# A change to a kernel

A Trainium2 kernel in raw Bass. Each change is traced through the code before it is run; then its result is given, and at the end why.

## The kernel

This version passes the check below. Parts that the changes do not touch are left out, as marked.

~~~python
from contextlib import ExitStack
import concourse.bass as bass
from concourse import mybir
F32 = mybir.dt.float32
BF16 = mybir.dt.bfloat16
I32 = mybir.dt.int32
U32 = mybir.dt.uint32
U16 = mybir.dt.uint16
ALU = mybir.AluOpType
ACT = mybir.ActivationFunctionType
AX_X = mybir.AxisListType.X
RMAX = bass.bass_isa.ReduceOp.max
P = 128
HEADS = 4
HS = 32
PLANES = 4
RING = 5
BIG = 1.0e30
LAYERS = 3
SPREAD = 60.0
COUNT = 256.0
OWN = 7
CLIPPED = 3
SKEW = 6
E_HI = 22026.465794806718
def build(nc, x, src, dst, q_w, k_w, v_w, gat_w, att_src, att_dst, gat_b, out):
    N, D = x.shape
    E = src.shape[0]
    DH = D // HEADS
    NB = -(-N // P)
    NR = NB * P
    FB = 5
    FC = FB * P
    NFC = NB // FB
    CH = 448
    NCH = -(-N // CH)
    NC = NCH * CH
    TAIL = N - (NB - 1) * P
    EP = 125
    ET = E // EP
    SET = 4
    SETS = ET // SET
    EARLY = 16
    EARLY_SETS = EARLY * sum(range(PLANES)) // SET
    INTO = [SETS - EARLY_SETS + EARLY * (PLANES - 1 - q) for q in range(PLANES)]
    CELLS = NR * NR
    HC = HEADS * HS + 2 * HEADS
    STEPS = NB // FB * NB
    AW = 400
    NA = NR // AW
    UR = 10
    ZN = CELLS // P // NR
    assert EP * ET == E and SETS % 4 == 0 and EARLY_SETS % 4 == 0 and SET == PLANES and sum(INTO) == ET and NB % RING == 0 and CELLS + EP < 2 ** 24
    with ExitStack() as ctx:
        def sb(name, shape, dt, span=ctx):
            return span.enter_context(nc.sbuf_tensor(name, shape, dt))
        def stage():
            return ExitStack()
        def psum(name, shape):
            return ctx.enter_context(nc.psum_tensor(name, shape, F32))
        def sem(name):
            return ctx.enter_context(nc.semaphore(name))
        plane = [nc.dram_tensor(f"plane{i}", (CELLS + P, 1), U16).ap() for i in range(PLANES)]
        plane_v = [a[0:CELLS, :].rearrange("(b p f) o -> b p (f o)", p=P, f=NR) for a in plane]
        counts = nc.dram_tensor("counts", (NR, NR), F32).ap()
        parts_q = nc.dram_tensor("parts_q", (P, 2, HEADS, NR), BF16).ap()
        parts_k = nc.dram_tensor("parts_k", (P, 2, HEADS, NR), BF16).ap()
        ROWS_Q, ROWS_K = ((0, 0, 1, 1), (0, 2, 1, 2)), ((0, 1, 0, 1), (2, 0, 2, 1))
        counts16 = nc.dram_tensor("counts16", (NR, NR), BF16).ap()
        ident = sb("ident", [P, P], F32)
        ident16 = sb("ident16", [P, P], BF16)
        den_sel = sb("den_sel", [P, P], F32)
        ones = sb("ones", [P, P], F32)
        zero16 = sb("zero16", [P, 512], BF16)
        feat_x1 = sb("feat_x1", [P, 2 * NR], F32)
        featT = feat_x1[:, 0:NR]
        x1 = feat_x1[:, NR:].rearrange("p (b f) -> p b f", f=P)
        outT = sb("outT", [P, NR], F32)
        total = outT[:, 0:NB * HEADS * (DH + 1)].rearrange("p (b h f) -> p b h f", h=HEADS, f=DH + 1)
        v_sb = sb("v_sb", [P, NB, P], F32)
        h_sb = v_sb
        sums0 = v_sb
        square = outT[:, 0:NB * D].rearrange("p (b f) -> p b f", f=D)
        w_gat = sb("w_gat", [P, P], F32)
        w_gatT = sb("w_gatT", [P, P], F32)
        att_blk = sb("att_blk", [P, 2 * HEADS], F32)
        bias = sb("bias", [P, 1], F32)
        bias_row = sb("bias_row", [P, D], F32)
        eps = sb("eps", [P, 1], F32)
        w_cat = sb("w_cat", [P, HC], F32)
        wad = sb("wad", [P, HEADS, P], F32)
        logit = sb("logit", [P, NB, 2 * HEADS], F32)
        stat = sb("stat", [P, 4, NB], F32)
        step_max = sb("step_max", [P, RING], F32)
        extreme = sb("extreme", [P, 2 * HEADS + 1], F32)
        extremes = sb("extremes", [P, 2 * HEADS + 1], F32)
        spread = sb("spread", [P, HEADS + 2], F32)
        rden = sb("rden", [P, NB, HEADS], F32)
        minus10 = sb("minus10", [P, 1], F32)
        plus10 = sb("plus10", [P, 1], F32)
        route_f = sb("route_f", [1, 3], F32)
        route = sb("route", [1, 3], I32)
        early = ctx.enter_context(stage())
        x_sb = sb("x_sb", [P, NB, D], F32, early)
        with stage() as span:
            w_pad = sb("w_pad", [P, 3, P], F32, span)
            zeros = sb("zeros", [P, NR], U16, span)
            lower = sb("lower", [EP, EP], BF16, span)
            dump_i = sb("dump_i", [EP, 1], I32, span)
            dump = sb("dump", [EP, 1], F32, span)
            src_sb = sb("src_sb", [EP, ET], I32, span)
            dst_sb = sb("dst_sb", [EP, ET], I32, span)
            key = sb("key", [EP, ET], F32, span)
            keyd = sb("keyd", [EP, ET], F32, span)
            diag = sb("diag", [EP, 2, SET * EP], F32, span)
            same = sb("same", [EP, 2, SET * EP], BF16, span)
            earlier = sb("earlier", [EP, 2, SET * EP], BF16, span)
            n_earlier = sb("n_earlier", [EP, 2, SET], F32, span)
            kfirst = sb("kfirst", [EP, 2, SET], F32, span)
            cell = sb("cell", [EP, 4, SET], U32, span)
            addend = sb("addend", [EP, 4, SET], U16, span)
            piece = sb("piece", [P, 2, 3, NR], BF16, span)
            rest = sb("rest", [P, 2, AW], F32, span)
        with stage() as span:
            pl_in = sb("pl_in", [P, RING, PLANES, FC], U16, span)
            v_in = sb("v_in", [P, RING, P], F32, span)
            k_in = sb("k_in", [P, RING, 2, HEADS, P], BF16, span)
            q_first = sb("q_first", [P, HEADS, NR], BF16, span)[:]
            q_second = feat_x1[:].bitcast(BF16).rearrange("p (h n) -> p h n", h=HEADS)
            cnt = sb("cnt", [P, RING, FC], F32, span)
            cnt16 = sb("cnt16", [P, RING, FC], BF16, span)
            cntT = sb("cntT", [P, FB, RING * P], BF16, span)
            wts = sb("wts", [P, UR, FC], F32, span)
        early.close()
        with stage() as span:
            g_hold = sb("g_hold", [P, NB * P], F32, span)
            h_in = sb("h_in", [P, RING, P], F32, span)
            c_in = sb("c_in", [P, RING, CH], F32, span)
            as_in = sb("as_in", [P, RING, HEADS], F32, span)
            g_wts = sb("g_wts", [P, RING, HEADS * CH], F32, span)
            g_num = sb("g_num", [P, CH], F32, span)
            g_den = sb("g_den", [P, CH], F32, span)
            absent = sb("absent", [P, CH], F32, span)
            r_pl = sb("r_pl", [P, PLANES, FC], U16, span)
            r_cnt = sb("r_cnt", [P, FC], F32, span)
            r_out = sb("r_out", [P, FC], F32, span)
            run_max = sb("run_max", [P, HEADS * CH], F32, span)[:]
            all_max = sb("all_max", [P, HEADS * CH], F32, span)[:]
            m_row = sb("m_row", [P, HEADS * CH], F32, span)[:]
        with stage() as span:
            room = sb("room", [P, NB * HEADS * 2 * (DH + 1)], F32, span)
            terms = room[:].rearrange("p (a f) -> p a f", f=2 * (DH + 1))
            sums = room[:, 0:FB * 500].rearrange("p (d f) -> p d f", d=FB)
            x_next = room[:, 0:NB * P].rearrange("p (b f) -> p b f", f=P)
            y_sb = room[:, 0:NB * D].rearrange("p (b f) -> p b f", f=D)
            parts = sb("parts", [P, NB * HEADS, 3, 2 * (DH + 1)], BF16, span)
            neg_as = sb("neg_as", [P, NB, HEADS], F32, span)
            scale_s = sb("scale_s", [P, NB, HEADS, 2], F32, span)
            scale_d = sb("scale_d", [P, 2, NB, HEADS], F32, span)
            ad_row = sb("ad_row", [P, HEADS, NR], F32, span)
            c16 = sb("c16", [P, RING, FC], BF16, span)
            chosen = sb("chosen", [P, UR, FC], BF16, span)
        acc = psum("acc", [P, 8, 512])
        psS = acc[:, 0:4]
        psO = acc[:, 4]
        psP = acc[:, 5:7]
        psK = [acc[:, 4], acc[:, 7]]
        psD = acc[:, 7]
        psU = [acc[:, 0:2, 0:FC // 2], acc[:, 2:4, 0:FC // 2]]
        psV = acc[:, 4:8:2, 0:FC // 2]
        psT = acc[:, 5].bitcast(BF16)
        G4 = [(m, g, min(4, NB - g)) for m, g in enumerate(range(0, NB, 4))]
        G3 = [(m, g, min(3, NB - g)) for m, g in enumerate(range(0, NB, 3))]
        LPREP = 2 + 2 * len(G3)
        MAXOPS = 1 + NB * (1 + HEADS)
        s_init = sem("s_init")
        s_pool0 = sem("s_pool0")
        s_edges = sem("s_edges")
        s_x = sem("s_x")
        s_zero = [[sem(f"s_zero{i}{u}") for u in "ab"] for i in range(PLANES)]
        s_chain = sem("s_chain")
        s_diag = sem("s_diag")
        s_key = sem("s_key")
        s_keyrow = sem("s_keyrow")
        s_dup = sem("s_dup")
        s_cell = sem("s_cell")
        s_same = sem("s_same")
        s_landed = sem("s_landed")
        s_scat = [sem(f"s_scat{i}") for i in range(PLANES)]
        s_pm = sem("s_pm")
        s_pe = sem("s_pe")
        s_plane = [sem(f"s_plane{i}") for i in range(RING)]
        s_kv = [sem(f"s_kv{i}") for i in range(RING)]
        s_pair = sem("s_pair")
        s_cnt = sem("s_cnt")
        s_qc = sem("s_qc")
        s_qk = sem("s_qk")
        s_exp = sem("s_exp")
        s_clip = sem("s_clip")
        s_w = sem("s_w")
        s_wlast = sem("s_wlast")
        s_pv = sem("s_pv")
        s_tr = sem("s_tr")
        s_trev = sem("s_trev")
        s_store = sem("s_store")
        s_rsum, s_rpl, s_rop, s_rtr, s_rev, s_rst = (sem(n) for n in ("s_rsum", "s_rpl", "s_rop", "s_rtr", "s_rev", "s_rst"))
        s_proj = sem("s_proj")
        s_first = sem("s_first")
        s_second = sem("s_second")
        s_rest = sem("s_rest")
        s_piece = sem("s_piece")
        s_parts = sem("s_parts")
        s_read = sem("s_read")
        s_c16 = sem("s_c16")
        s_tot = sem("s_tot")
        s_num = sem("s_num")
        s_den = sem("s_den")
        s_res = sem("s_res")
        s_ep = sem("s_ep")
        s_b1 = sem("s_b1")
        s_b1e = sem("s_b1e")
        s_x1 = sem("s_x1")
        s_b2 = sem("s_b2")
        s_b2e = sem("s_b2e")
        s_lw = sem("s_lw")
        s_lp = sem("s_lp")
        s_lpe = sem("s_lpe")
        s_wad = sem("s_wad")
        s_ad = sem("s_ad")
        s_c = [sem(f"s_c{i}") for i in range(RING)]
        s_rm = sem("s_rm")
        s_amax = sem("s_amax")
        s_m = sem("s_m")
        s_z = sem("s_z")
        s_zm = sem("s_zm")
        s_ez = sem("s_ez")
        s_gw = sem("s_gw")
        s_gpv = sem("s_gpv")
        s_relu = sem("s_relu")
        s_layer = sem("s_layer")
        s_f = sem("s_f")
        s_fe = sem("s_fe")
        s_var = sem("s_var")
        s_std = sem("s_std")
        s_lay = sem("s_lay")
        s_lay2 = sem("s_lay2")
        s_own = sem("s_own")
        s_route = sem("s_route")
        s_ext = sem("s_ext")
        s_ar = sem("s_ar")
        s_sc = sem("s_sc")
        s_sce = sem("s_sce")
        s_term = sem("s_term")
        s_part = sem("s_part")
        s_low = sem("s_low")
        s_adr = sem("s_adr")
        s_adre = sem("s_adre")
        s_fc = [sem(f"s_fc{i}") for i in range(RING)]
        s_chosen = sem("s_chosen")
        s_sign = sem("s_sign")
        s_chlast = sem("s_chlast")
        s_head = sem("s_head")
        s_fsum = sem("s_fsum")
        s_comb = sem("s_comb")
        s_xn = sem("s_xn")
        s_xt = sem("s_xt")
        s_xte = sem("s_xte")
        s_stand = sem("s_stand")
        s_fin = sem("s_fin")
        s_out = sem("s_out")
        def heads(ap):
            return ap.rearrange("p (h c) -> p h c", h=HEADS)
        def stand(eng):
            eng.sem_inc(s_stand, 1)
        def one(ap):
            return ap.rearrange("p b f -> p (b f)")
        block = ctx.enter_context(nc.Block())
        @block.sync
        def _(sp):
            sp.dma_start(src_sb[:], src.rearrange("(p t) -> p t", p=EP)).then_inc(s_edges, 16)
            sp.dma_start(dst_sb[:], dst.rearrange("(p t) -> p t", p=EP)).then_inc(s_edges, 16)
            sp.wait_ge(s_init, 1)
            sp.dma_start(x_sb[:, 0:NB - 1, :], x[0:(NB - 1) * P, :].rearrange("(b p) d -> p b d", p=P)).then_inc(s_x, 16)
            sp.dma_start(x_sb[0:TAIL, NB - 1, :], x[(NB - 1) * P:N, :]).then_inc(s_x, 16)
            for j, w in enumerate((q_w, k_w, v_w)):
                sp.dma_start(heads(w_pad[0:D, j, :])[:, :, 0:DH], heads(w)).then_inc(s_x, 16)
            for i in range(PLANES):
                flat = plane[i][0:CELLS, :].rearrange("(p a f) o -> p a (f o)", p=P, a=ZN)
                for u in range(2):
                    sp.dma_start(flat[:, u, :], zeros[:]).then_inc(s_zero[i][u], 16)
                with sp.Fori(1, ZN // 2) as k:
                    for u in range(2):
                        sp.wait_ge(s_zero[i][u], 16 * k)
                        sp.dma_start(one(flat[:, bass.ds(2 * k + u, 1), :]), zeros[:]).then_inc(s_zero[i][u], 16)
                for a in range(ZN // 2 * 2, ZN):
                    sp.wait_ge(s_zero[i][a % 2], 16 * (a // 2))
                    sp.dma_start(flat[:, a, :], zeros[:]).then_inc(s_zero[i][a % 2], 16)
            for t, (rows_of, dest) in enumerate(((ROWS_Q, parts_q), (ROWS_K, parts_k))):
                sp.wait_ge(s_piece, (t + 1) * NA)
                for k in range(2):
                    for g in range(4):
                        for h in range(HEADS):
                            sp.dma_start(dest[g * HS:(g + 1) * HS, k, h, :], piece[h * HS:(h + 1) * HS, t, rows_of[k][g], :]
                                         ).then_inc(s_parts, 16)
            sp.wait_ge(s_parts, 16 * 64)
            for i in range(PLANES):
                sp.wait_ge(s_scat[i], 16 * INTO[i])
            sp.dma_start(q_first, parts_q[:, 0, :, :]).then_inc(s_qc, 16)
            sp.dma_start(q_second, parts_q[:, 1, :, :]).then_inc(s_qc, 16)
            with sp.Fori(0, NFC) as c:
                with sp.Fori(0, NB // RING) as i:
                    for j in range(RING):
                        n = c * NB + i * RING + j
                        blk = i * RING + j
                        sp.wait_ge(s_qk, HEADS * (n + 1))
                        sp.dma_start(k_in[:, j].rearrange("p k h f -> p (k h) f"),
                                     parts_k.rearrange("p k h n -> p (k h) n")[:, :, bass.ds(blk * P, P)]).then_inc(s_kv[j], 16)
                        sp.wait_ge(s_pv, HEADS * (n + 1))
                        sp.dma_start(v_in[:, j, :], one(v_sb[:, bass.ds(blk, 1), :])).then_inc(s_kv[j], 16)
                        sp.wait_ge(s_cnt, n + 1)
                        for q in range(PLANES):
                            sp.dma_start(pl_in[:, j, q, :],
                                         plane_v[q][bass.ds(blk, 1), :, bass.ds(c * FC, FC)].rearrange("b p f -> p (b f)")
                                         ).then_inc(s_plane[j], 16)
            sp.wait_ge(s_store, 16 * (STEPS // RING) + 16)
            with sp.Fori(0, LAYERS) as l:
                sp.wait_ge(s_b2e, len(G4))
                sp.wait_ge(s_layer, l + 1)
                for h in range(HEADS):
                    rows = slice(HS * h, HS * h + DH)
                    sp.dma_start(heads(w_gat[rows, :])[:, :, 0:DH],
                                 gat_w[bass.ds(l, 1), DH * h:DH * h + DH, :].rearrange("l k (h c) -> k (l h) c", h=HEADS)
                                 ).then_inc(s_lw, 16)
                    sp.dma_start(att_blk[rows, h:h + 1],
                                 att_src[bass.ds(l, 1), h:h + 1, :].rearrange("l h c -> c (l h)")).then_inc(s_lw, 16)
                    sp.dma_start(att_blk[rows, HEADS + h:HEADS + h + 1],
                                 att_dst[bass.ds(l, 1), h:h + 1, :].rearrange("l h c -> c (l h)")).then_inc(s_lw, 16)
                    sp.dma_start(bias[rows, :],
                                 gat_b[bass.ds(l, 1), DH * h:DH * h + DH].rearrange("l c -> c l")).then_inc(s_lw, 16)
                sp.dma_start(bias_row[:], gat_b[bass.ds(l, 1), :].partition_broadcast(P).rearrange("p l c -> p (l c)")).then_inc(s_lw, 16)
                sp.wait_ge(s_route, l + 1)
                stand(sp)
                general = sp.value_load(route[0:1, 0:1], min_val=0, max_val=1)
                g = sp.value_load(route[0:1, 1:2], min_val=0, max_val=LAYERS)
                f = sp.value_load(route[0:1, 2:3], min_val=0, max_val=LAYERS)
                with sp.If(general == 1):
                    with sp.Fori(0, NFC) as c:
                        with sp.Fori(0, NB) as b:
                            sp.wait_ge(s_rsum, g * STEPS + c * NB + b + 1)
                            for q in range(PLANES):
                                sp.dma_start(r_pl[:, q, :],
                                             plane_v[q][bass.ds(b, 1), :, bass.ds(c * FC, FC)].rearrange("b p f -> p (b f)")
                                             ).then_inc(s_rpl, 16)
                    sp.wait_ge(s_rst, 16 * (g + 1) * STEPS + 16)
                    stand(sp)
                    counts_v = counts.rearrange("(b p) f -> b p f", p=P)
                    def load(c, blk, j):
                        sp.dma_start(c_in[:, j, :], counts_v[bass.ds(blk, 1), :, bass.ds(c * CH, CH)]
                                     .rearrange("b p f -> p (b f)")).then_inc(s_c[j], 16)
                        sp.dma_start(h_in[:, j, :], one(h_sb[:, bass.ds(blk, 1), :])).then_inc(s_c[j], 16)
                        sp.dma_start(as_in[:, j, :], one(logit[:, bass.ds(blk, 1), 0:HEADS])).then_inc(s_c[j], 16)
                    with sp.Fori(0, NCH) as c:
                        t = g * NCH + c
                        sp.wait_ge(s_gpv, t * NB + RING)
                        for j in range(RING):
                            load(c, j, j)
                        with sp.Fori(1, NB // RING) as i:
                            for j in range(RING):
                                sp.wait_ge(s_rm, t * MAXOPS + 1 + (1 + HEADS) * (i * RING + j - RING + 1))
                                load(c, i * RING + j, j)
                        sp.wait_ge(s_rm, (t + 1) * MAXOPS)
                        stand(sp)
                        with sp.Fori(0, NB // RING) as i:
                            for j in range(RING):
                                sp.wait_ge(s_gpv, t * NB + i * RING + j + 1)
                                load(c, i * RING + j, j)
                with sp.Else():
                    counts16_v = counts16.rearrange("(b p) f -> b p f", p=P)
                    with sp.Fori(0, NFC) as c:
                        with sp.Fori(0, NFC) as i:
                            for j in range(RING):
                                n = (f * NFC + c) * NB + i * RING + j
                                sp.wait_ge(s_head, HEADS * n + HEADS)
                                sp.dma_start(c16[:, j, :], counts16_v[bass.ds(i * RING + j, 1), :, bass.ds(c * FC, FC)]
                                             .rearrange("b p f -> p (b f)")).then_inc(s_fc[j], 16)
            sp.wait_ge(s_fin, 1)
            sp.dma_start(out[0:(NB - 1) * P, :].rearrange("(b p) d -> p b d", p=P), y_sb[:, 0:NB - 1, :]).then_inc(s_out, 16)
            sp.dma_start(out[(NB - 1) * P:N, :], y_sb[0:TAIL, NB - 1, :]).then_inc(s_out, 16)
            sp.wait_ge(s_out, 32)
        @block.gpsimd
        def _(pool):
            nc.gpsimd.memset(ones[:], 1.0).then_inc(s_pool0, 1)
            nc.gpsimd.memset(den_sel[:], 0.0).then_inc(s_pool0, 1)
            pool.wait_ge(s_pool0, 2)
            nc.gpsimd.affine_select(out=ident[:], in_=ones[:], compare_op=ALU.is_equal, fill=0.0, base=0,
                                    pattern=[[-1, P]], channel_multiplier=1).then_inc(s_pool0, 1)
            nc.gpsimd.affine_select(out=heads(den_sel[:]), in_=heads(den_sel[:]), compare_op=ALU.not_equal, fill=1.0,
                                    base=-DH, pattern=[[-HS, HEADS], [0, HS]], channel_multiplier=1).then_inc(s_pool0, 1)
            nc.gpsimd.affine_select(out=lower[:], in_=ones[0:EP, 0:EP], compare_op=ALU.is_gt, fill=0.0, base=0,
                                    pattern=[[-1, EP]], channel_multiplier=1).then_inc(s_pool0, 1)
            nc.gpsimd.affine_select(out=ident16[:], in_=ones[:], compare_op=ALU.is_equal, fill=0.0, base=0,
                                    pattern=[[-1, P]], channel_multiplier=1).then_inc(s_pool0, 1)
            nc.gpsimd.iota(dump_i[:], [[0, 1]], base=CELLS, channel_multiplier=1).then_inc(s_pool0, 1)
            pool.sem_inc(s_amax, 1)
            pool.sem_inc(s_comb, 1)
            def scatter_set(g, slot, into):
                pool.wait_ge(s_cell, g + 1)
                for k, (q, before) in enumerate(into):
                    if not isinstance(before, int) or before > 0:
                        pool.wait_ge(s_scat[q], 16 * before)
                    stand(pool)
                    nc.gpsimd.indirect_dma_start(plane[q], bass.IndirectOffsetOnAxis(cell[:, slot, k:k + 1], 0),
                                                 addend[:, slot, k:k + 1], None, compute_op=ALU.add).then_inc(s_scat[q], 16)
                pool.sem_inc(s_landed, 1)
            def cleared(q):
                for u in range(2):
                    pool.wait_ge(s_zero[q][u], 16 * ((ZN + 1 - u) // 2))
            pool.sem_inc(s_landed, 3)
            order = [q for planes in range(1, PLANES) for r in range(EARLY) for q in range(planes)]
            for g in range(EARLY_SETS):
                into = []
                for t in range(g * SET, (g + 1) * SET):
                    q, before = order[t], order[:t].count(order[t])
                    if before == 0:
                        cleared(q)
                    into.append((q, before))
                scatter_set(g, g % 4, into)
            cleared(PLANES - 1)
            scatter_set(EARLY_SETS, 0, [(q, INTO[q] - (SETS - EARLY_SETS)) for q in range(PLANES)])
            for g in range(1, 4):
                scatter_set(EARLY_SETS + g, g, [(q, INTO[q] - (SETS - EARLY_SETS) + g) for q in range(PLANES)])
            with pool.Fori(EARLY_SETS // 4 + 1, SETS // 4) as i:
                for slot in range(4):
                    g = i * 4 + slot
                    scatter_set(g, slot, [(q, g + (INTO[q] - SETS)) for q in range(PLANES)])
            with pool.Fori(0, STEPS // RING) as i:
                for j in range(RING):
                    n = i * RING + j
                    for h in range(CLIPPED):
                        pool.wait_ge(s_cnt, n + 1 + RING)
                        pool.wait_ge(s_exp, n * HEADS + h + 1)
                        stand(pool)
                        w = wts[:, (j * HEADS + h) % UR, :]
                        nc.gpsimd.tensor_tensor(w, w, cnt[:, j, :], ALU.mult).then_inc(s_w, 1)
            with pool.Fori(0, LAYERS) as l:
                pool.wait_ge(s_ext, l + 1)
                stand(pool)
                nc.gpsimd.partition_all_reduce(extremes[:], extreme[:], P, RMAX).then_inc(s_ar, 1)
                pool.wait_ge(s_route, l + 1)
                stand(pool)
                general = pool.value_load(route[0:1, 0:1], min_val=0, max_val=1)
                g = pool.value_load(route[0:1, 1:2], min_val=0, max_val=LAYERS)
                f = pool.value_load(route[0:1, 2:3], min_val=0, max_val=LAYERS)
                with pool.If(general == 1):
                    with pool.Fori(0, NCH) as c:
                        pool.wait_ge(s_rm, (g * NCH + c + 1) * MAXOPS)
                        stand(pool)
                        nc.gpsimd.partition_all_reduce(all_max, run_max, P, RMAX).then_inc(s_amax, 1)
                with pool.Else():
                    W = DH + 1
                    s4 = sums[:, :, 0:HEADS * 4 * W].rearrange("p d (h f) -> p d h f", h=HEADS)
                    both, low = s4[:, :, :, 0:2 * W], s4[:, :, :, W:2 * W]
                    def mask(t, i, j):
                        n = (t * (NB // RING) + i) * RING + j
                        pool.wait_ge(s_sign, 2 * n + 2)
                        pool.wait_ge(s_fc[j], 16 * (t * (NB // RING) + i + 1))
                        stand(pool)
                        o = chosen[:, (j * HEADS + HEADS - 1) % UR, :]
                        nc.gpsimd.tensor_tensor(o, o, c16[:, j, :], ALU.mult).then_inc(s_chlast, 1)
                    def combine(c, k):
                        t = f * NFC + c
                        if k == 0:
                            pool.wait_ge(s_fsum, (t + 1) * FB + 1)
                        else:
                            pool.wait_ge(s_comb, 4 * t + k + 1)
                        stand(pool)
                        if k == 0:
                            last = nc.gpsimd.tensor_tensor(both, both, s4[:, :, :, 2 * W:4 * W], ALU.add)
                        elif k == 1:
                            last = nc.gpsimd.tensor_tensor(
                                low, sums[:, :, HEADS * 4 * W:HEADS * 5 * W].rearrange("p d (h f) -> p d h f", h=HEADS),
                                low, ALU.subtract)
# ... lines 483 to 490 left out
                    def chunk(c, before):
                        t = f * NFC + c
                        for j in range(RING):
                            mask(t, 0, j)
                            if before and j >= 1:
                                combine(c - 1, j - 1)
                        with pool.Fori(1, NB // RING) as i:
                            for j in range(RING):
                                mask(t, i, j)
# ... lines 500 to 505 left out
        def _(pe):
# ... lines 507 to 516 left out
            def bank(m):
                if m >= 2:
                    pe.wait_ge(s_pe, m - 1)
                return psP[:, m % 2, :]
# ... lines 521 to 534 left out
            for t in range(2):
                with pe.Fori(0, NA // 4) as i:
                    for u in range(4):
                        pe.wait_ge(s_rest, t * NA + i * 4 + u + 1)
                        nc.tensor.matmul(psS[:, u, 0:AW], w_pad[0:D, t, :], featT[0:D, bass.ds((i * 4 + u) * AW, AW)],
                                         start=True, stop=True).then_inc(s_proj, 1)
            with pe.Fori(0, SETS // 2) as i:
# ... lines 542 to 546 left out
            def scores(c, n, j, h, k):
# ... lines 548 to 553 left out
                for half in range(2):
                    for t, q in enumerate((q_first, q_second)):
                        last = nc.tensor.matmul(psU[h % 2][:, half, :], k_in[:, j, t, h, :],
                                                q[:, h, bass.ds(c * FC + half * (FC // 2), FC // 2)],
                                                start=(t == 0), stop=(t == 1))
                last.then_inc(s_qk, 1)
            def transposes(n, j):
                pe.wait_ge(s_c16, n + 1)
                pe.wait_ge(s_trev, n + 1)
                for d in range(FB):
                    last = nc.tensor.transpose(psT[:, d * P:(d + 1) * P], cnt16[:, j, d * P:(d + 1) * P], ident16[:])
                last.then_inc(s_tr, 1)
            def sums(n, j, h):
                if h == HEADS - 1:
                    pe.wait_ge(s_wlast, n + 1)
                else:
                    pe.wait_ge(s_w, CLIPPED * n + h + 1)
                for half in range(2):
                    last = nc.tensor.matmul(psV[HS * h:HS * h + HS, half, :], v_in[:, j, HS * h:HS * h + HS],
                                            wts[:, (j * HEADS + h) % UR, half * (FC // 2):(half + 1) * (FC // 2)],
                                            start=False, stop=False, skip_group_check=True)
                last.then_inc(s_pv, 1)
            def clear_sums():
                nc.tensor.matmul(psO[:, 0:CH], zero16[:, 0:P], zero16[:, 0:CH],
                                 start=True, stop=False, skip_group_check=True)
            def spread_den():
                nc.tensor.matmul(psD[:, 0:CH], den_sel[:], num[:], start=True, stop=True).then_inc(s_den, 1)
            def step(c, i, j, last):
                n = c * NB + i * RING + j
                for h in range(HEADS):
                    more, hh = divmod(h + SKEW, HEADS)
                    if not (last and j + more >= RING):
                        scores(c + (j + more) // RING if isinstance(i, int) else c, n + more, (j + more) % RING, hh,
                               c * (NB // RING) + i + (j + more) // RING)
                    if h == 0:
                        transposes(n, j)
                    sums(n, j, h)
            def chunk(c, last):
                pe.wait_ge(s_tot, c + 1)
                for half in range(2):
                    nc.tensor.matmul(psV[:, half, :], zero16[:, 0:P], zero16[:, 0:FC // 2], start=True, stop=False,
                                     skip_group_check=True)
                with pe.Fori(0, NB // RING - 1) as i:
                    for j in range(RING):
                        step(c, i, j, False)
                for j in range(RING):
                    step(c, NB // RING - 1, j, last)
            pe.wait_ge(s_qc, 32)
            for u in range(SKEW):
                scores(0, u // HEADS, u // HEADS, u % HEADS, 0)
            with pe.Fori(0, NFC - 1) as c:
# ... lines 605 to 621 left out
            with pe.Fori(0, LAYERS) as l:
# ... lines 623 to 635 left out
                pe.wait_ge(s_wad, l + 1)
                stand(pe)
                with pe.Fori(0, NR // AW) as i:
                    for h in range(HEADS):
                        pe.wait_ge(s_adre, (l * (NR // AW) + i) * HEADS + h + 1)
                        nc.tensor.matmul(psS[:, h, 0:AW], wad[:, h, :], featT[:, bass.ds(i * AW, AW)],
                                         start=True, stop=True).then_inc(s_adr, 1)
                pe.wait_ge(s_adre, (l + 1) * (NR // AW) * HEADS + HEADS)
                pe.wait_ge(s_route, l + 1)
                stand(pe)
                general = pe.value_load(route[0:1, 0:1], min_val=0, max_val=1)
                g = pe.value_load(route[0:1, 1:2], min_val=0, max_val=LAYERS)
                f = pe.value_load(route[0:1, 2:3], min_val=0, max_val=LAYERS)
                with pe.If(general == 1):
# ... lines 650 to 658 left out
                    pe.wait_ge(s_rev, (g + 1) * STEPS + 1)
                    stand(pe)
                    with pe.Fori(0, NCH) as c:
                        t = g * NCH + c
# ... lines 663 to 678 left out
                with pe.Else():
                    pe.wait_ge(s_part, (f + 1) * 4)
                    pe.wait_ge(s_low, (f + 1) * 2)
                    stand(pe)
                    W = DH + 1
                    with pe.Fori(0, NFC) as c:
# ... lines 685 to 727 left out
        def _(act):
            act.sem_inc(s_read, 1)
            act.sem_inc(s_trev, 1)
            act.sem_inc(s_tot, 1)
            act.sem_inc(s_adre, HEADS)
            act.sem_inc(s_fsum, 1)
            act.sem_inc(s_store, 16)
# ... lines 735 to 747 left out
            for t in range(2):
                with act.Fori(0, NA // 4) as i:
                    for u in range(4):
                        at = bass.ds((i * 4 + u) * AW, AW)
                        m = t * NA + i * 4 + u
                        act.wait_ge(s_proj, m + 1)
                        nc.scalar.copy(piece[:, t, 0, at], psS[:, u, 0:AW]).then_inc(s_first, 1)
                        act.wait_ge(s_rest, m + 5)
                        nc.scalar.copy(piece[:, t, 1, at], rest[:, u % 2, :]).then_inc(s_second, 1)
            act.wait_ge(s_key, 1)
            with act.Fori(0, SETS // 2) as i:
# ... lines 759 to 780 left out
            def turned(c, i, j):
                k = c * (NB // RING) + i
                act.wait_ge(s_tr, k * RING + j + 1 + RING)
                if j == 0:
                    act.wait_ge(s_store, 16 * (k + 1))
                nc.scalar.copy(cntT[:, :, j * P:(j + 1) * P], psT[:, 0:FC].rearrange("p (d f) -> p d f", d=FB)).then_inc(s_trev, 1)
                if j == RING - 1:
                    act.wait_ge(s_trev, (k + 1) * RING + 1)
                    act.dma_start(rows16[bass.ds(c, 1), :, :, bass.ds(i * RING * P, RING * P)].rearrange("c p d n -> p (c d) n"),
                                  cntT[:]).then_inc(s_store, 16)
            def chunk_sums(c):
                act.wait_ge(s_pv, HEADS * (NB * (c + 1) + RING))
                nc.scalar.copy(outT[:, bass.ds(c * FC, FC)].rearrange("p (k f) -> p k f", k=2), psV).then_inc(s_tot, 1)
            exps(0, 0)
            turned(0, 0, 0)
# ... lines 796 to 820 left out
            with act.Fori(0, LAYERS) as l:
# ... lines 822 to 827 left out
                for m, g, k in G3:
# ... lines 829 to 832 left out
                    nc.scalar.copy(logit[:, g:g + k, :], ps[:, :, P:HC]).then_inc(s_lpe, 1)
                with act.Fori(0, NR // AW) as i:
                    for h in range(HEADS):
                        act.wait_ge(s_adr, (l * (NR // AW) + i) * HEADS + h + 1)
                        nc.scalar.copy(ad_row[:, h, bass.ds(i * AW, AW)], psS[:, h, 0:AW]).then_inc(s_adre, 1)
                act.wait_ge(s_route, l + 1)
                stand(act)
                general = act.value_load(route[0:1, 0:1], min_val=0, max_val=1)
                g = act.value_load(route[0:1, 1:2], min_val=0, max_val=LAYERS)
                f = act.value_load(route[0:1, 2:3], min_val=0, max_val=LAYERS)
                with act.If(general == 1):
                    rows32 = counts.rearrange("(c d p) n -> c p d n", d=FB, p=P)
                    with act.Fori(0, NFC) as c:
                        with act.Fori(0, NB) as b:
# ... lines 847 to 849 left out
                            nc.scalar.copy(r_out[:, 0:512], acc[:, 0, :])
                            nc.scalar.copy(r_out[:, 512:FC], acc[:, 1, 0:FC - 512]).then_inc(s_rev, 1)
                            act.wait_ge(s_rev, m + 2)
                            act.dma_start(rows32[bass.ds(c, 1), :, :, bass.ds(b * P, P)].rearrange("c p d n -> p (c d) n"),
# ... lines 854 to 869 left out
                with act.Else():
# ... lines 871 to 876 left out
                    for k in range(2):
                        for half in range(2):
                            act.wait_ge(s_term, 4 * f + 2 * k + half + 1)
                            a = slice(half * NB * HEADS // 2, (half + 1) * NB * HEADS // 2)
                            nc.scalar.copy(parts[:, a, k, :], terms[:, a, :]).then_inc(s_part, 1)
                    act.wait_ge(s_adre, (l + 1) * (NR // AW) * HEADS + HEADS)
                    def sign(n, c, blk, j):
                        h = HEADS - 1
                        o = chosen[:, (j * HEADS + h) % UR, :]
                        act.wait_ge(s_head, HEADS * (n + RING) + h + 1 - UR)
                        stand(act)
                        nc.scalar.activation(o, ad_row[:, h, bass.ds(c * FC, FC)], ACT.Sign,
                                             bias=one(logit[:, bass.ds(blk, 1), h:h + 1])).then_inc(s_sign, 1)
                        act.wait_ge(s_sign, 2 * n + 1)
                        nc.scalar.activation(o, o, ACT.Relu).then_inc(s_sign, 1)
                    def chunk_sums(t):
                        act.wait_ge(s_head, HEADS * ((t + 1) * NB + RING))
                        act.wait_ge(s_comb, 4 * t + 1)
                        for d in range(FB):
                            nc.scalar.copy(sums[:, d, :], acc[:, d, 0:500]).then_inc(s_fsum, 1)
                    def chunk(c, last):
                        t = f * NFC + c
                        with act.Fori(0, NB // RING - 1) as i:
                            for jj in range(RING):
                                sign(t * NB + i * RING + jj + 1, c, i * RING + jj + 1, (jj + 1) % RING)
                        for j in range(1, RING):
                            sign(t * NB + NB - RING + j, c, NB - RING + j, j)
                        if not last:
                            sign((t + 1) * NB, c + 1, 0, 0)
                        chunk_sums(t)
# ... lines 907 to 916 left out
        def _(dve):
            steps = [0]
            def link(ins):
                steps[0] += 1
                ins.then_inc(s_chain, 1)
                dve.wait_ge(s_chain, steps[0])
# ... lines 923 to 945 left out
            link(nc.vector.tensor_copy(dump[:], dump_i[:]))
            link(nc.vector.scalar_tensor_tensor(key[:], dst_sb[:], float(NR), src_sb[:], ALU.mult, ALU.add))
            nc.vector.tensor_scalar(keyd[:], key[:], dump[:, 0:1], None, ALU.subtract).then_inc(s_key, 1)
            dve.wait_ge(s_key, 1)
            for t in range(2):
                with dve.Fori(0, NA // 4) as i:
                    for u in range(4):
                        at = bass.ds((i * 4 + u) * AW, AW)
                        m = t * NA + i * 4 + u
                        dve.wait_ge(s_first, m + 1)
                        nc.vector.tensor_tensor(rest[:, u % 2, :], psS[:, u, 0:AW], piece[:, t, 0, at], ALU.subtract
                                                ).then_inc(s_rest, 1)
                        dve.wait_ge(s_second, m + 1)
                        nc.vector.tensor_tensor(piece[:, t, 2, at], rest[:, u % 2, :], piece[:, t, 1, at], ALU.subtract
                                                ).then_inc(s_piece, 1)
            NDUP = 8
# ... lines 962 to 964 left out
                    def after(k):
                        dve.wait_ge(s_dup, i * NDUP + k)
                    def sets(ap):
                        return ap.rearrange("p (q e) -> p q e", q=SET)
# ... lines 969 to 993 left out
            def epilogue(c_now, floor, pv_done, num, den):
                dve.wait_ge(*pv_done)
                nc.vector.tensor_copy(num[:], psO[:, 0:CH]).then_inc(s_num, 1)
                dve.wait_ge(s_den, c_now + 1)
                nc.vector.tensor_scalar(den[:], psD[:, 0:CH], floor, None, ALU.add).then_inc(s_ep, 1)
                dve.wait_ge(s_ep, c_now * 3 + 1)
                nc.vector.reciprocal(den[:], den[:]).then_inc(s_ep, 1)
                dve.wait_ge(s_ep, c_now * 3 + 2)
            def pair(n, k, j, q):
                if q == 0:
                    dve.wait_ge(s_plane[j], 16 * PLANES * (k + 1))
                nc.vector.tensor_tensor(pl_in[:, j, q, :], pl_in[:, j, q, :], pl_in[:, j, q + 1, :], ALU.add).then_inc(s_pair, 1)
            def count(n, j):
                dve.wait_ge(s_pair, 2 * n + 2)
                dve.wait_ge(s_tr, n + 1)
                stand(dve)
                nc.vector.tensor_tensor_reduce(cnt[:, j, :], pl_in[:, j, 0, :], pl_in[:, j, 2, :], 1.0,
                                               step_max[:, j:j + 1], ALU.add, ALU.max, step_max[:, j:j + 1]).then_inc(s_cnt, 1)
            def clip(n, j, h):
                dve.wait_ge(s_pv, HEADS * (n + RING) + h + 1 - UR)
                dve.wait_ge(s_qk, HEADS * (n + RING) + h + 1)
                nc.vector.tensor_scalar(wts[:, (j * HEADS + h) % UR, :].rearrange("p (k f) -> p k f", k=2), psU[h % 2],
                                        10.0, -10.0, ALU.min, ALU.max).then_inc(s_clip, 1)
            def last_head(n, j):
                dve.wait_ge(s_exp, HEADS * (n + 1))
                dve.wait_ge(s_cnt, n + 1 + RING)
                w = wts[:, (j * HEADS + HEADS - 1) % UR, :]
                nc.vector.scalar_tensor_tensor(w, w, E_HI, cnt[:, j, :], ALU.min, ALU.mult).then_inc(s_wlast, 1)
            def step(n, k, j, more):
                jj, kk = (j + 1) % RING, k + (j + 1) // RING
                if more:
                    clip(n + 1, jj, 0)
                    pair(n + 1, kk, jj, 0)
                    clip(n + 1, jj, 1)
                    pair(n + 1, kk, jj, 2)
                last_head(n, j)
                if more:
                    clip(n + 1, jj, 2)
                    count(n + 1, jj)
# ... lines 1033 to 1037 left out
            def chunk(c, last):
                with dve.Fori(0, NB // RING - last) as i:
                    for j in range(RING):
                        step(c * NB + i * RING + j, c * (NB // RING) + i, j, True)
                if last:
                    for j in range(RING):
                        step(STEPS - RING + j, STEPS // RING - 1, j, j < RING - 1)
# ... lines 1045 to 1056 left out
            def layernorm(n, x_sb):
                link(nc.vector.tensor_reduce(stat[:, 0, :], x_sb, AX_X, ALU.add))
                link(nc.vector.tensor_scalar(stat[:, 0, :], stat[:, 0, :], 1.0 / D, None, ALU.mult))
                link(nc.vector.tensor_tensor(x_sb, x_sb, stat[:, 0, :].unsqueeze(2).to_broadcast([P, NB, D]), ALU.subtract))
                link(nc.vector.tensor_tensor(square, x_sb, x_sb, ALU.mult))
                nc.vector.tensor_reduce(stat[:, 1, :], square, AX_X, ALU.add).then_inc(s_var, 1)
                dve.wait_ge(s_std, n)
                link(nc.vector.reciprocal(stat[:, 3, :], stat[:, 2, :]))
            def wide(ap):
                return ap.rearrange("p b (h c) -> p b h c", h=HEADS)[:, :, :, 0:DH]
            def narrow(ap):
                return ap.rearrange("p b (h c) -> p b h c", h=HEADS)
# ... lines 1069 to 1073 left out
            def heads_of(flat):
                return flat.rearrange("p (h f) -> p h f", h=HEADS)
            with dve.Fori(0, LAYERS) as l:
# ... lines 1077 to 1097 left out
                dve.wait_ge(s_route, l + 1)
                stand(dve)
                general = dve.value_load(route[0:1, 0:1], min_val=0, max_val=1)
                g = dve.value_load(route[0:1, 1:2], min_val=0, max_val=LAYERS)
# ... lines 1102 to 1105 left out
                dve.wait_ge(s_lay2, 2 * l + 2)
                stand(dve)
                with dve.If(general == 1):
                    with dve.Fori(0, NFC) as c:
                        with dve.Fori(0, NB) as b:
                            m = g * STEPS + c * NB + b
                            dve.wait_ge(s_rpl, 16 * PLANES * (m + 1))
                            dve.wait_ge(s_rtr, m + 1)
                            nc.vector.tensor_tensor(r_pl[:, 0, :], r_pl[:, 0, :], r_pl[:, 1, :], ALU.add).then_inc(s_rop, 1)
# ... lines 1115 to 1117 left out
                    with dve.Fori(0, NCH) as c:
# ... lines 1119 to 1140 left out
                        dve.wait_ge(s_m, 4 * t + 4)
                        stand(dve)
                        with dve.Fori(0, NB // RING) as i:
                            for j in range(RING):
# ... lines 1145 to 1162 left out
                with dve.Else():
                    W = DH + 1
                    top = extremes[:, 0:HEADS].unsqueeze(1).to_broadcast([P, NB, HEADS])
                    own = [0]
                    def link2(ins, k):
                        own[0] += 1
                        ins.then_inc(s_own, 1)
                        dve.wait_ge(s_own, OWN * f + own[0])
# ... lines 1171 to 1190 left out
                    link2(nc.vector.tensor_scalar(neg_as[:], logit[:, :, 0:HEADS], -1.0, None, ALU.mult), 0)
                    dve.wait_ge(s_adre, (l + 1) * (NR // AW) * HEADS + HEADS)
                    stand(dve)
                    with dve.Fori(0, NFC) as c:
                        with dve.Fori(0, NB // RING) as i:
                            for j in range(RING):
# ... lines 1197 to 1199 left out
                                for h in range(HEADS - 1):
                                    dve.wait_ge(s_head, HEADS * (n + RING) + h + 1 - UR)
                                    nc.vector.scalar_tensor_tensor(chosen[:, (j * HEADS + h) % UR, :],
                                                                   ad_row[:, h, bass.ds(c * FC, FC)],
                                                                   one(neg_as[:, bass.ds(i * RING + j, 1), h:h + 1]),
                                                                   c16[:, j, :], ALU.is_ge, ALU.mult).then_inc(s_chosen, 1)
# ... lines 1206 to 1224 left out
_INS = ["x", "src", "dst", "L0_gnn_qW", "L0_gnn_kW", "L0_gnn_vW", "L1_gnn_W", "L1_gnn_att_src", "L1_gnn_att_dst", "L1_gnn_bias"]
def kernel(**inputs):
# ... lines 1227 to 1232 left out
    for name in _INS:
        a = _np.ascontiguousarray(inputs[name])
        arrays[f"in_{name}_dram"] = a
        args.append(nc.dram_tensor(f"in_{name}_dram", a.shape, _mybir.dt.from_np(a.dtype), kind="ExternalInput").ap())
    x = inputs["x"]
    args.append(nc.dram_tensor("out_0_dram", x.shape, _mybir.dt.float32, kind="ExternalOutput").ap())
# ... lines 1239 to 1242 left out
~~~

## The check

Each version is built for the chip and then run in the instruction-level simulator with its race detector on. The run must end, and the outputs must be finite and agree with the reference within bounds. A version can fail by a data race, a semaphore race, a deadlock, NaN or inf, wrong values, a read of memory that it has not written, or a refusal by the build. The simulator fills memory that was never written with NaN and refuses most reads of bytes that still belong to an earlier tile.

## Change 1, to the kernel above

~~~diff
--- before.py
+++ after.py
@@ -21,7 +21,7 @@
 COUNT = 256.0
 OWN = 7
 CLIPPED = 3
-SKEW = 6
+SKEW = 8
 E_HI = 22026.465794806718
 def build(nc, x, src, dst, q_w, k_w, v_w, gat_w, att_src, att_dst, gat_b, out):
     N, D = x.shape
@@ -103,6 +103,7 @@
         early = ctx.enter_context(stage())
         x_sb = sb("x_sb", [P, NB, D], F32, early)
         with stage() as span:
+            piece = sb("piece", [P, 2, 3, NR], BF16, span)
             w_pad = sb("w_pad", [P, 3, P], F32, span)
             zeros = sb("zeros", [P, NR], U16, span)
             lower = sb("lower", [EP, EP], BF16, span)
@@ -119,14 +120,13 @@
             kfirst = sb("kfirst", [EP, 2, SET], F32, span)
             cell = sb("cell", [EP, 4, SET], U32, span)
             addend = sb("addend", [EP, 4, SET], U16, span)
-            piece = sb("piece", [P, 2, 3, NR], BF16, span)
             rest = sb("rest", [P, 2, AW], F32, span)
         with stage() as span:
-            pl_in = sb("pl_in", [P, RING, PLANES, FC], U16, span)
+            q_first = sb("q_first", [P, HEADS, NR], BF16, span)[:]
+            q_second = feat_x1[:].bitcast(BF16).rearrange("p (h n) -> p h n", h=HEADS)
             v_in = sb("v_in", [P, RING, P], F32, span)
             k_in = sb("k_in", [P, RING, 2, HEADS, P], BF16, span)
-            q_first = sb("q_first", [P, HEADS, NR], BF16, span)[:]
-            q_second = feat_x1[:].bitcast(BF16).rearrange("p (h n) -> p h n", h=HEADS)
+            pl_in = sb("pl_in", [P, RING, PLANES, FC], U16, span)
             cnt = sb("cnt", [P, RING, FC], F32, span)
             cnt16 = sb("cnt16", [P, RING, FC], BF16, span)
             cntT = sb("cntT", [P, FB, RING * P], BF16, span)
@@ -303,8 +303,6 @@
                             sp.dma_start(dest[g * HS:(g + 1) * HS, k, h, :], piece[h * HS:(h + 1) * HS, t, rows_of[k][g], :]
                                          ).then_inc(s_parts, 16)
             sp.wait_ge(s_parts, 16 * 64)
-            for i in range(PLANES):
-                sp.wait_ge(s_scat[i], 16 * INTO[i])
             sp.dma_start(q_first, parts_q[:, 0, :, :]).then_inc(s_qc, 16)
             sp.dma_start(q_second, parts_q[:, 1, :, :]).then_inc(s_qc, 16)
             with sp.Fori(0, NFC) as c:
@@ -319,6 +317,7 @@
                         sp.dma_start(v_in[:, j, :], one(v_sb[:, bass.ds(blk, 1), :])).then_inc(s_kv[j], 16)
                         sp.wait_ge(s_cnt, n + 1)
                         for q in range(PLANES):
+                            sp.wait_ge(s_scat[q], 16 * INTO[q])
                             sp.dma_start(pl_in[:, j, q, :],
                                          plane_v[q][bass.ds(blk, 1), :, bass.ds(c * FC, FC)].rearrange("b p f -> p (b f)")
                                          ).then_inc(s_plane[j], 16)
@@ -344,6 +343,8 @@
                 g = sp.value_load(route[0:1, 1:2], min_val=0, max_val=LAYERS)
                 f = sp.value_load(route[0:1, 2:3], min_val=0, max_val=LAYERS)
                 with sp.If(general == 1):
+                    sp.wait_ge(s_adre, (l + 1) * (NR // AW) * HEADS + HEADS)
+                    stand(sp)
                     with sp.Fori(0, NFC) as c:
                         with sp.Fori(0, NB) as b:
                             sp.wait_ge(s_rsum, g * STEPS + c * NB + b + 1)
~~~

### Trace

1. The hunks in order:
 - `SKEW` goes from 6 to 8: scores run further ahead of sums, touching psU (banks 0-3), `wts`, `k_in`, `s_clip`, `s_qk` and `s_kv`.
 - `piece` moves to the head of the first span.
 - The second span becomes `q_first`, `v_in`, `k_in`, `pl_in`, with the rest unchanged.
 - SP drops the four `s_scat` waits before the `q_first` load.
 - SP waits on `s_scat[q]` before each `pl_in` load.
 - SP's general branch gains an `s_adre` wait and `stand(sp)`.

2. Sizes. `NR // AW` must cover NR, and `CELLS + EP < 2 ** 24`. NR = 128·NB divisible by 400 gives NB = 25, NR = 3200, FC = 640, NFC = 5, ZN = 25. `piece` is 2·3·3200·2 = 38400 bytes. `q_first` is 4·3200·2 = 25600, `v_in` 2560 and `k_in` 10240, together 38400. So `q_first`, `v_in` and `k_in` lie exactly over `piece`, and `pl_in` starts where `w_pad` starts. Each span holds the same buffers as before, so the totals do not grow.

3. Can the `q_first`, `k_in` or `v_in` loads hit live `piece` bytes? SP issues 2·2·4·4 = 64 reads of `piece` and then runs `sp.wait_ge(s_parts, 16 * 64)`. Each group follows `s_piece >= (t + 1) * NA`, which DVE raises after waiting for ACT's `s_first` and `s_second`. Thus writers and readers are finished, and the parts have landed in DRAM. `q_second` covers featT, whose last printed reads are the projections behind `s_proj`, `s_first` and `s_piece`. This closes.

4. Can a `pl_in` load overwrite scatter operands? For n = 0, plane 0 is loaded once `s_scat[0]` is full while planes 1-3 may still be scattering. Slot 0 occupies offsets 38400-43520: `w_pad` is 38400-39936 and `zeros` 39936-46336. `cell` and `addend` lie beyond both. `w_pad` is dead after the projections. `zeros` is read by the clearing DMAs; Pool executes `cleared(q)` for every plane, the last before set EARLY_SETS, and the final scatter to plane 0 is later. A full `s_scat[0]` therefore implies all clears. Slot 1 starts after plane 3's wait for n = 0, hence after every scatter. The waits ask for final totals, so repeating them is harmless.

5. Do earlier clips write live first-span bytes? `wts` begins at 38400 + 25600 + 12800 + 6400 + 6400 = 89600. Up to `cell` the first span needs about 54.8 KB plus 16·ET, so it reaches 89600 only for ET above roughly 2100, E above 260,000. E is not printed; for N near 3200 an ordinary edge count stays far below. `cnt`, which could touch `rest`, is written by `count`, after planes have landed.

6. PSUM. Early scores write banks 0-3. psK is banks 4 and 7. Bank 4 is cleared by `chunk(0)`, after score 7. With two psU buffers score 7 needs clip 5, `clip(1, 1)`, which DVE places behind `pair(1, ..., 0)`, hence behind all scatters. The edge phase's reads are over by then.

7. Does skew 8 close a cycle? `divmod(h + 8, 4)` gives (2, h). Before sums v PE issues score v+8, which needs score v+6 read (by its clip, or for head 3 by ACT) by the two psU buffers; the wait itself is in the left-out lines of `scores`. That clip or read of v+6 needs sums v-4 by `s_pv`, and PE has already issued through v-1.
 - v = 4n: clip(n+1,2) follows `last_head(n)`, which needs exps of block n and `cnt`, both independent of sums 4n.
 - v = 4n+1: (n+1,3) has no clip; ACT reads that score, behind its wait for `count(n+1)`, whose `s_tr` wait is for block n-4.
 - v = 4n+3: clip(n+2,1) precedes `last_head(n+1)`, so DVE's wait for exps there does not hold it.

8. ACT: `exps(0, 0)` precedes `turned(0, 0, 0)`. Transpose 0 now follows score 8, which needs `last_head(0)`, hence exp(0,3), already earlier on ACT. The later loop is left out. At a chunk end the last sum needs clip(NB+1,1), before `last_head(NB)`, so DVE's wait for exps in `last_head(NB)` does not hold `chunk_sums`.

9. Loads: k for n+2 needs scores n-3, v needs sums n-3, and planes of n+1 need count n-4; all precede the demand. The prologue runs u = 0..7 for blocks 0 and 1. In the last group of RING blocks of the last chunk j = 3 and 4 are skipped, as j+2 ≥ 5. At inner chunk ends `(j + more) // RING` picks c+1.

10. The `s_adre` total is 32(l+1)+4. ACT raises it before its own `s_route` wait, and PE's matmuls do not depend on SP's branch. The wait is satisfiable.

11. The riskiest accesses are the slot 0 `pl_in` loads over `w_pad` and `zeros` with other scatters in flight; the finished projections close them for `w_pad`, and Pool's `cleared(PLANES - 1)` before the last plane 0 scatters closes them for `zeros`. The remaining doubt lies in left-out ACT and PE lines. A pass is forecast.

Verdict before the run: it passes the check (chance of passing: 80 in 100).

### Result

The version passed the check.

## Why change 1 passed

A near version read memory that it had not written, or went out of bounds:

~~~text
RuntimeError: Attempt to read data for sbuf tensor cell (id: 48) accessed memory that's potentially conflicting with
  - k_in (line 56, 
~~~

From that version to this one:

~~~diff
--- before.py
+++ after.py
@@ -104,4 +104,5 @@
         x_sb = sb("x_sb", [P, NB, D], F32, early)
         with stage() as span:
+            piece = sb("piece", [P, 2, 3, NR], BF16, span)
             w_pad = sb("w_pad", [P, 3, P], F32, span)
             zeros = sb("zeros", [P, NR], U16, span)
@@ -120,12 +121,11 @@
             cell = sb("cell", [EP, 4, SET], U32, span)
             addend = sb("addend", [EP, 4, SET], U16, span)
-            piece = sb("piece", [P, 2, 3, NR], BF16, span)
             rest = sb("rest", [P, 2, AW], F32, span)
         with stage() as span:
-            pl_in = sb("pl_in", [P, RING, PLANES, FC], U16, span)
+            q_first = sb("q_first", [P, HEADS, NR], BF16, span)[:]
+            q_second = feat_x1[:].bitcast(BF16).rearrange("p (h n) -> p h n", h=HEADS)
             v_in = sb("v_in", [P, RING, P], F32, span)
             k_in = sb("k_in", [P, RING, 2, HEADS, P], BF16, span)
-            q_first = sb("q_first", [P, HEADS, NR], BF16, span)[:]
-            q_second = feat_x1[:].bitcast(BF16).rearrange("p (h n) -> p h n", h=HEADS)
+            pl_in = sb("pl_in", [P, RING, PLANES, FC], U16, span)
             cnt = sb("cnt", [P, RING, FC], F32, span)
             cnt16 = sb("cnt16", [P, RING, FC], BF16, span)
~~~

The easiest place to break is the loads SP issues while Pool still scatters. The passing kernel ran `sp.wait_ge(s_scat[i], 16 * INTO[i])` for every plane before `q_first`, `k_in` or `v_in`. That block is gone, so those loads can run while `cell` and `addend` are being read.

The layout now protects them. `piece` takes 38400 bytes at the head of the first span, and `q_first` 25600, `v_in` 2560 and `k_in` 10240 fill exactly those bytes. `sp.wait_ge(s_parts, 16 * 64)` shows that `piece` has been read. `pl_in` lies later and keeps its guard in `sp.wait_ge(s_scat[q], 16 * INTO[q])`.

The near version had `pl_in` first, so `k_in` spanned 28160 to 38400, and `piece` stood after `addend`. There `cell` began near 16258 + 16·`ET`. Its message names a read of `cell` conflicting with `k_in`; the reader is likely the scatter's `cell[:, slot, k:k + 1]`.

The rule that decides is the simulator's refusal, stated in the check and seen in the message. The Trainium skill's DMA page adds that the completion semaphore is what orders one DMA's bytes against a later one.

On a chip. No chip run of this version is shown, and a pass in the simulator leaves that open.

The trace in hindsight. The forecast was right. Steps 2 and 3 decided it: the 38400-byte match and the `s_parts` wait. Step 4 closed the partial `pl_in` load: plane 0 of slot 0 is 1280 bytes, 38400 to 39680, within `w_pad`.

Step 5 left `ET` open. If the message is an overlap of bytes, the near layout puts `ET` at about 740 to 1380, below the roughly 2180 at which `cell` would reach `wts`; here `cell` then falls mostly under `cnt`, written only after the planes land.

Step 7 rested on the left-out waits of `scores`, step 8 on `exps` and the later ACT loop; step 3 saw only printed reads of `featT`. The run settles these for the simulator, on the inputs checked.

To carry over. When a wait that covered several loads is narrowed to one of them, lay out in bytes what each freed load overwrites in the earlier span, and find the semaphore that shows those bytes' last reader is done.
